# A change to a kernel

A Trainium2 kernel in Tile for eight cores. Each change is traced through the code before it is run; then its result is given, and at the end why.

## The inputs

From the reference program:

~~~python
kernel_name = 'mk_sandwich_d1_jaxref_r8_ecb6a4'
~~~

The reference program's inputs, by name, type and shape, before any split over the cores:

~~~text
L0_attn_x: bfloat16 [16, 256, 256]
L0_attn_in_proj_w: bfloat16 [1288, 256]
L0_attn_conv_w: bfloat16 [768, 4]
L0_attn_conv_b: bfloat16 [768]
L0_attn_dt_bias: bfloat16 [8]
L0_attn_A_log: bfloat16 [8]
L0_attn_D: bfloat16 [8]
L0_attn_norm_w: bfloat16 [512]
L0_attn_out_proj_w: bfloat16 [256, 512]
L0_ffn_gate_w: bfloat16 [64, 256]
L0_ffn_w_gate: bfloat16 [64, 176, 256]
L0_ffn_w_up: bfloat16 [64, 176, 256]
L0_ffn_w_down: bfloat16 [64, 256, 176]
L0_ffn_sh_gate: bfloat16 [352, 256]
L0_ffn_sh_up: bfloat16 [352, 256]
L0_ffn_sh_down: bfloat16 [256, 352]
~~~

## The kernel

This version passes the check below.

~~~python
from contextlib import ExitStack
import concourse.bass as bass
from concourse import mybir
from concourse.kernels.custom_comms import mesh
BF = mybir.dt.bfloat16
F32 = mybir.dt.float32
FP16 = mybir.dt.float16
I16 = mybir.dt.int16
I32 = mybir.dt.int32
U32 = mybir.dt.uint32
AF = mybir.ActivationFunctionType
OP = mybir.AluOpType
AX = mybir.AxisListType
ALLC = ("core_a", "core_b", "hbm")
G8 = [list(range(8))]
EPS = 1e-5
NE = 8
KT = 6
KS = 3
NOV = NE * (KT - KS)
NOV0 = 6
NH = 4
def input_shard_spec():
    return {
        "L0_attn_x": (ALLC, None, None),
        "L0_ffn_w_gate": (ALLC, None, None),
        "L0_ffn_w_up": (ALLC, None, None),
        "L0_ffn_w_down": (ALLC, None, None),
    }
def kernel(tc, ins, outs):
    nc = tc.nc
    V, S, T, P, Y_ = nc.vector, nc.scalar, nc.tensor, nc.gpsimd, nc.sync
    Xd = nc.dram_tensor("Xd", (4096, 256), BF)
    Yd = nc.dram_tensor("Yd", (4096 + 384, 256), BF)
    with tc.sbuf_pool(name="cst", bufs=1) as cst, \
         tc.sbuf_pool(name="wk", bufs=2) as wk, \
         ExitStack() as es_:
        ps_cm = tc.psum_pool(name="ps", bufs=1)
        ps = ps_cm.__enter__()
        at_cm = tc.sbuf_pool(name="at", bufs=1)
        at = at_cm.__enter__()
        nmm = 4
        def pt(shape, dt, tag, bufs):
            return ps.tile(shape, dt, name=tag, tag=tag, bufs=bufs)
        def tp(shape, dt=BF):
            return pt(shape, dt, "tp", 2)
        def mm(shape):
            return pt(shape, F32, "mm", nmm)
        def wtp(shape, dt=BF):
            return pt(shape, dt, "wt", 2)
        x_bf = cst.tile([128, 4, 256], BF, name="x_bf")
        Y_.dma_start(out=x_bf[:], in_=ins["L0_attn_x"][:, :, :].flatten_outer_dims().rearrange("(j p) d -> p j d", p=128))
        win = at.tile([128, 10, 256], BF, name="win")
        wi = ins["L0_attn_in_proj_w"]
        wind = at.tile([8, 256], BF, name="wind")
        cw_b = at.tile([128, 6, 4], BF, name="cw_b")
        cb_b = at.tile([128, 6], BF, name="cb_b")
        nw_b = at.tile([128, 4], BF, name="nw_b")
        hv_b = at.tile([128, 3, 8], BF, name="hv_b")
        with nc.allow_non_contiguous_dma(reason="small vectors"):
            S.dma_start(out=wind[:], in_=wi[1280:1288, :])
            S.dma_start(out=win[:, 8:10, :], in_=wi[1024:1280, :].rearrange("(j p) d -> p j d", p=128))
            for i, nm in enumerate(["L0_attn_dt_bias", "L0_attn_A_log", "L0_attn_D"]):
                Y_.dma_start(out=hv_b[:, i, :], in_=ins[nm][:].partition_broadcast(128))
            S.dma_start(out=win[:, 4:8, :], in_=wi[512:1024, :].rearrange("(j p) d -> p j d", p=128))
            S.dma_start(out=cw_b[:], in_=ins["L0_attn_conv_w"][:, :].rearrange("(j p) k -> p j k", p=128))
            Y_.dma_start(out=cb_b[:], in_=ins["L0_attn_conv_b"][:].rearrange("(j p) -> p j", p=128))
            S.dma_start(out=win[:, 0:4, :], in_=wi[0:512, :].rearrange("(j p) d -> p j d", p=128))
            Y_.dma_start(out=nw_b[:], in_=ins["L0_attn_norm_w"][:].rearrange("(j p) -> p j", p=128))
        nhalf = cst.tile([128, 8], F32, name="nhalf")
        V.memset(nhalf[:], -0.5)
        S.preload_act_table_set("natural_log_exp_and_others")
        def iota(dst, pattern, base=0, cm=0):
            P.iota(dst, pattern=pattern, base=base, channel_multiplier=cm, allow_small_or_imprecise_dtypes=True)
        cmp_ = cst.tile([128, 128], FP16, name="cmp_")
        iota(cmp_[:], [[1, 128]], 0, -1)
        ident_t = cst.tile([128, 128], BF, name="ident_t")
        P.tensor_scalar(ident_t[:], cmp_[:], 0.0, None, op0=OP.is_equal)
        ident = ident_t[:]
        uext_t = cst.tile([128, 256], BF, name="uext_t")
        P.tensor_scalar(uext_t[:, 0:128], cmp_[:], 0.0, None, op0=OP.is_ge)
        V.memset(uext_t[:, 128:256], 1.0)
        uext = uext_t[:]
        triu = uext_t[:, 0:128]
        onesm = uext_t[:, 128:256]
        trilS_t = cst.tile([128, 128], BF, name="trilS_t")
        P.tensor_scalar(trilS_t[:], cmp_[:], 0.0, None, op0=OP.is_lt)
        trilS = trilS_t[:]
        def late_consts():
            triuSh = cst.tile([128, 256], FP16, name="triuSh")
            V.tensor_scalar(triuSh[:, 0:128], cmp_[:], 0.0, -1.0, op0=OP.is_le, op1=OP.mult)
            V.memset(triuSh[:, 128:256], 1.0)
            c_reset = cst.tile([128, 256], F32, name="c_reset")
            iota(c_reset[:], [[0, 8], [1, 32]])
            V.tensor_scalar(c_reset[:], c_reset[:], 0.0, None, op0=OP.is_gt)
            c_lo = cst.tile([128, 1024], I16, name="c_lo")
            iota(c_lo[:], [[1, 32], [0, 32]])
            c_hi = cst.tile([128, 768], I16, name="c_hi")
            iota(c_hi[:], [[1, 24], [0, 32]], -32)
            c_tid = cst.tile([128, 32], FP16, name="c_tid")
            iota(c_tid[:], [[512, 8], [1, 4]], -2048, 4)
            c_sel = cst.tile([32, 512], FP16, name="c_sel")
            iota(c_sel[:], [[-32, 4], [1, 128]], 0, -1)
            V.tensor_scalar(c_sel[:], c_sel[:], 0.0, None, op0=OP.is_equal)
            c_iota_s = cst.tile([128, 6], F32, name="c_iota_s")
            iota(c_iota_s[:], [[128, 6]], 0, 1)
            c_dummy = cst.tile([128, 6], F32, name="c_dummy")
            iota(c_dummy[:, 0:3], [[128, 3]], 4096, 1)
            iota(c_dummy[:, 3:6], [[0, 3]], 4096, 1)
            c_thr = cst.tile([128, 3], F32, name="c_thr")
            iota(c_thr[:], [[128, 3]], 384, 0)
            c_kk = cst.tile([128, 24], F32, name="c_kk")
            iota(c_kk[:], [[0, 8], [1, 3]])
            c_oi = cst.tile([128, 576], BF, name="c_oi")
            iota(c_oi[:], [[1, 24], [0, 24]])
            c_ev = cst.tile([128, 24], BF, name="c_ev")
            iota(c_ev[:], [[1, 8], [0, 3]])
            c_q = cst.tile([128, 24], BF, name="c_q")
            iota(c_q[:], [[1, 24]], -24)
            return triuSh, c_reset, c_lo, c_hi, c_tid, c_sel, c_iota_s, c_dummy, c_thr, c_kk, c_oi, c_ev, c_q
        def ln_stats(src, n, name):
            mv = wk.tile([128, n, 2], F32, name=f"mv_{name}")
            for j in range(n):
                st = wk.tile([128, 6], F32, name=f"st_{name}")
                V.bn_stats(out=st[:], in_=src(j))
                V.bn_aggr(out=mv[:, j, :], in_=st[:])
            return mv
        def rstd_of(var_ap, n, name):
            t = wk.tile([128, n], F32, name=f"rt_{name}")
            V.tensor_scalar(t[:], var_ap, EPS, None, op0=OP.add)
            r = wk.tile([128, n], F32, name=f"rs_{name}")
            P.tensor_tensor(r[:], t[:], nhalf[:, 0:n], op=OP.pow)
            return r
        epst = cst.tile([128, 1], F32, name="epst")
        V.memset(epst[:], EPS)
        def rstd_act(var_ap, n, name, bias=None):
            t = wk.tile([128, n], F32, name=f"rt_{name}")
            S.activation(t[:], var_ap, AF.Ln, bias=epst[:] if bias is None else bias)
            r = wk.tile([128, n], F32, name=f"rs_{name}")
            S.activation(r[:], t[:], AF.Exp, scale=-0.5)
            return r
        xnT = at.tile([128, 2, 512], BF, name="xnT")
        mv1 = ln_stats(lambda j: x_bf[:, j, :], 4, "l1")
        r1 = rstd_of(mv1[:, :, 1], 4, "l1")
        for j in range(4):
            xn = at.tile([128, 256], BF, name="xn", bufs=2)
            xn_i = V.tensor_scalar(xn[:], x_bf[:, j, :], mv1[:, j, 0:1], r1[:, j:j + 1], op0=OP.subtract, op1=OP.mult)
            t = tp([128, 2, 128])
            for kh in range(2):
                T.transpose(t[:, kh, :], xn[:, kh * 128:(kh + 1) * 128], ident)
            (V.tensor_copy if j % 2 else S.copy)(xnT[:, :, j * 128:(j + 1) * 128], t[:])
        def late(ins_):
            tc.add_manual_dep(ins_.ins, xn_i.ins.name, mybir.DependencyInfo(mybir.DependencyClass.Sync, mybir.DependencyReason.DATA), reason="later loads wait until the first ones are in use")
        wo = at.tile([128, 2, 512], BF, name="wo")
        late(Y_.dma_start(out=wo[:], in_=ins["L0_attn_out_proj_w"][:, :].rearrange("(j p) e -> p j e", p=128)))
        gw = cst.tile([64, 256], BF, name="gw")
        late(Y_.dma_start(out=gw[:], in_=ins["L0_ffn_gate_w"][:, :]))
        wgn = cst.tile([88, 8, 2, 256], BF, name="wgn")
        wun = cst.tile([88, 8, 2, 256], BF, name="wun")
        wdn = cst.tile([128, 8, 2, 176], BF, name="wdn")
        late(Y_.dma_start(out=wgn[:], in_=ins["L0_ffn_w_gate"][:, :, :].rearrange("e (a p) d -> p e a d", p=88)))
        late(Y_.dma_start(out=wun[:], in_=ins["L0_ffn_w_up"][:, :, :].rearrange("e (a p) d -> p e a d", p=88)))
        late(Y_.dma_start(out=wdn[:], in_=ins["L0_ffn_w_down"][:, :, :].rearrange("e (a p) f -> p e a f", p=128)))
        sgu = cst.tile([88, 2, 4, 256], BF, name="sgu")
        late(Y_.dma_start(out=sgu[:, 0], in_=ins["L0_ffn_sh_gate"][:, :].rearrange("(j p) d -> p j d", p=88)))
        late(Y_.dma_start(out=sgu[:, 1], in_=ins["L0_ffn_sh_up"][:, :].rearrange("(j p) d -> p j d", p=88)))
        sd = cst.tile([128, 2, 352], BF, name="sd")
        late(Y_.dma_start(out=sd[:], in_=ins["L0_ffn_sh_down"][:, :].rearrange("(j p) f -> p j f", p=128)))
        zt = cst.tile([128, 256], BF, name="zt")
        V.memset(zt[:], 0.0)
        late(Y_.dma_start(out=Yd[:, :].rearrange("(p j) d -> p j d", p=128), in_=zt[:].unsqueeze(1).to_broadcast([128, 35, 256])))
        winT = at.tile([128, 2, 1288], BF, name="winT")
        t = wtp([128, 2, 8])
        for kh in range(2):
            T.transpose(t[:, kh, :], wind[:, kh * 128:(kh + 1) * 128], ident[0:8, 0:8])
        V.tensor_copy(winT[:, :, 1280:1288], t[:])
        def win_t(a, copy):
            t = wtp([128, 2, 2, 128])
            for u in range(2):
                for kh in range(2):
                    T.transpose(t[:, kh, u, :], win[:, a + u, kh * 128:(kh + 1) * 128], ident)
            copy(winT[:, :, a * 128:(a + 2) * 128], t[:].rearrange("p k u c -> p k (u c)"))
        cwf = at.tile([128, 6, 4], F32, name="cwf")
        cbf = at.tile([128, 6], F32, name="cbf")
        hvf = at.tile([128, 3, 8], F32, name="hvf")
        nwf = at.tile([128, 4], F32, name="nwf")
        Dc = at.tile([128, 4], F32, name="Dc")
        with tc.issue_after(xn_i.ins):
            V.tensor_copy(hvf[:], hv_b[:])
        aneg = at.tile([128, 8], F32, name="aneg", bufs=2)
        S.activation(aneg[:], hvf[:, 1, :], AF.Exp)
        m = mm([128, 4, 8])
        for j in range(4):
            for kh in range(2):
                T.matmul(m[:, j, :], xnT[:, kh, j * 128:(j + 1) * 128], winT[:, kh, 1280:1288], start=kh == 0, stop=kh == 1)
        dtv = at.tile([128, 4, 8], F32, name="dtv")
        V.tensor_tensor(dtv[:], m[:], hvf[:, 0, :].unsqueeze(1).to_broadcast([128, 4, 8]), op=OP.add)
        dab = at.tile([128, 4, 8], F32, name="dab")
        V.scalar_tensor_tensor(dab[:], dtv[:], -1.0, dtv[:], op0=OP.mult, op1=OP.min)
        S.activation(dab[:], dab[:], AF.Exp)
        S.activation(dab[:], dab[:], AF.Ln, bias=1.0)
        dt_ = at.tile([128, 4, 8], F32, name="dt_")
        V.scalar_tensor_tensor(dt_[:], dtv[:], 0.0, dab[:], op0=OP.max, op1=OP.add)
        dA = at.tile([128, 4, 8], F32, name="dA")
        V.scalar_tensor_tensor(dA[:], dt_[:], -1.0, aneg[:].unsqueeze(1).to_broadcast([128, 4, 8]), op0=OP.mult, op1=OP.mult)
        dAb = at.tile([128, 4, 8], BF, name="dAb")
        V.tensor_copy(dAb[:], dA[:])
        triD = at.tile([128, 4, 8, 128], BF, name="triD")
        for j in range(4):
            for h in range(8):
                (P if h % 2 else V).tensor_scalar(triD[:, j, h, :], trilS, dA[:, j, h:h + 1], 1.0, op0=OP.mult, op1=OP.mult)
        win_t(8, S.copy)
        with tc.issue_after(xn_i.ins):
            V.tensor_copy(cwf[:], cw_b[:])
            V.tensor_copy(cbf[:], cb_b[:])
            V.tensor_copy(nwf[:], nw_b[:])
            hd = hvf[:, 2, :].rearrange("p (t a) -> p t a", a=2)
            V.tensor_copy(Dc[0:64, :], hd[0:64, :, 0])
            V.tensor_copy(Dc[64:128, :], hd[64:128, :, 1])
        xbc = at.tile([128, 6, 2, 260], BF, name="xbc")
        V.memset(xbc[:, :, :, 0:3], 0.0)
        xcv = at.tile([128, 6, 512], BF, name="xcv")
        diag = at.tile([128, 4, 4, 128], BF, name="diag")
        def in_proj(c, copy):
            m = mm([128, 512])
            for kh in range(2):
                T.matmul(m[:], winT[:, kh, 512 + c * 128:512 + (c + 1) * 128], xnT[:, kh, :], start=kh == 0, stop=kh == 1)
            copy(xbc[:, c, :, 3:259], m[:].rearrange("p (b l) -> p b l", b=2))
        def conv_pe(c, dslot):
            for k in range(4):
                V.tensor_scalar(diag[:, dslot, k, :], ident, cwf[:, c, k:k + 1], None, op0=OP.mult)
            m2 = mm([128, 512])
            for k in range(4):
                T.matmul(m2[:].rearrange("p (b l) -> p b l", b=2), diag[:, dslot, k, :], xbc[:, c, :, k:k + 256], start=k == 0, stop=k == 3)
            return m2
        def conv_v(c, E):
            acc = at.tile([128, 512], F32, name="acc", bufs=3)
            av = acc[:].rearrange("p (b l) -> p b l", b=2)
            E.tensor_scalar(av, xbc[:, c, :, 0:256], cwf[:, c, 0:1], 1.0, op0=OP.mult, op1=OP.mult)
            for k in range(1, 4):
                E.scalar_tensor_tensor(av, xbc[:, c, :, k:k + 256], cwf[:, c, k:k + 1], av, op0=OP.mult, op1=OP.add)
            return acc
        win_t(4, V.tensor_copy)
        win_t(6, S.copy)
        in_proj(4, V.tensor_copy)
        in_proj(5, S.copy)
        in_proj(1, V.tensor_copy)
        in_proj(2, V.tensor_copy)
        M0s, M1s = [], []
        for b in range(2):
            t0, t1 = 2 * b, 2 * b + 1
            M0 = at.tile([128, 8, 256], BF, name="M0", bufs=2)
            M1 = at.tile([128, 8, 128], BF, name="M1", bufs=2)
            M0s.append(M0)
            M1s.append(M1)
            for hp in range(4):
                d = mm([128, 2, 256])
                for a in range(2):
                    h = 2 * hp + a
                    T.matmul(d[:, a, 0:128], triD[:, t0, h, :], triu, start=True, stop=True)
                    T.matmul(d[:, a, 128:256], triD[:, t0, h, :], onesm, start=True, stop=False)
                    T.matmul(d[:, a, 128:256], dAb[:, t1, h:h + 1].to_broadcast([128, 128]), triu, start=False, stop=True)
                S.activation(M0[:, 2 * hp:2 * hp + 2, :], d[:], AF.Exp)
            for hq in range(2):
                d = mm([128, 4, 128])
                for a in range(4):
                    T.matmul(d[:, a, :], triD[:, t1, 4 * hq + a, :], triu, start=True, stop=True)
                last_exp = S.activation(M1[:, 4 * hq:4 * hq + 4, :], d[:], AF.Exp)
        a1 = conv_v(1, V)
        a2 = conv_v(2, V)
        def silu(out, src, **kw):
            with tc.issue_after(last_exp.ins):
                S.activation(out, src, AF.Silu, **kw)
        for c, sl in ((4, 0), (5, 1)):
            m2 = conv_pe(c, sl)
            silu(xcv[:, c, :], m2[:], bias=cbf[:, c:c + 1])
        in_proj(3, S.copy)
        a3 = conv_pe(3, 3)
        silu(xcv[:, 3, :], a3[:], bias=cbf[:, 3:4])
        in_proj(0, S.copy)
        m0 = conv_pe(0, 2)
        silu(xcv[:, 1, :], a1[:], bias=cbf[:, 1:2])
        silu(xcv[:, 0, :], m0[:], bias=cbf[:, 0:1])
        cbms = []
        for b in range(2):
            t0, t1 = 2 * b, 2 * b + 1
            m = mm([128, 384])
            T.matmul(m[:, 0:256], xcv[:, 4, t0 * 128:t0 * 128 + 128], xcv[:, 5, t0 * 128:t0 * 128 + 256], start=True, stop=True)
            T.matmul(m[:, 256:384], xcv[:, 4, t1 * 128:t1 * 128 + 128], xcv[:, 5, t1 * 128:t1 * 128 + 128], start=True, stop=True)
            cbm = at.tile([128, 384], BF, name="cbm", bufs=2)
            V.tensor_tensor(cbm[:, 0:256], m[:, 0:256], uext, op=OP.mult)
            V.tensor_tensor(cbm[:, 256:384], m[:, 256:384], triu, op=OP.mult)
            cbms.append(cbm)
        silu(xcv[:, 2, :], a2[:], bias=cbf[:, 2:3])
        for b in range(2):
            cbm, M0, M1 = cbms[b], M0s[b], M1s[b]
            for hp in range(4):
                V.tensor_tensor(M0[:, 2 * hp:2 * hp + 2, :], M0[:, 2 * hp:2 * hp + 2, :], cbm[:, 0:256].unsqueeze(1).to_broadcast([128, 2, 256]), op=OP.mult)
            for hq in range(2):
                P.tensor_tensor(M1[:, 4 * hq:4 * hq + 4, :], M1[:, 4 * hq:4 * hq + 4, :], cbm[:, 256:384].unsqueeze(1).to_broadcast([128, 4, 128]), op=OP.mult)
        win_t(0, V.tensor_copy)
        win_t(2, V.tensor_copy)
        sz = at.tile([128, 4, 512], BF, name="sz")
        for c in range(4):
            m = mm([128, 512])
            for kh in range(2):
                T.matmul(m[:], winT[:, kh, c * 128:(c + 1) * 128], xnT[:, kh, :], start=kh == 0, stop=kh == 1)
            silu(sz[:, c, :], m[:])
        Xs = at.tile([128, 4, 512], BF, name="Xs")
        for j in range(4):
            t = tp([128, 4, 128])
            for c in range(4):
                T.transpose(t[:, c, :], xcv[:, c, j * 128:(j + 1) * 128], ident)
            V.tensor_tensor(Xs[:, j, :].rearrange("p (h d) -> p h d", h=8), t[:].rearrange("p c (a d) -> p (c a) d", a=2), dt_[:, j, :].unsqueeze(2).to_broadcast([128, 8, 64]), op=OP.mult)
        triuSh, c_reset, c_lo, c_hi, c_tid, c_sel, c_iota_s, c_dummy, c_thr, c_kk, c_oi, c_ev, c_q = late_consts()
        woT = at.tile([128, 4, 256], BF, name="woT")
        yg = at.tile([128, 4, 512], BF, name="yg")
        sq = at.tile([128, 4, 512], BF, name="sq")
        for b in range(2):
            t0, t1 = 2 * b, 2 * b + 1
            M0, M1 = M0s[b], M1s[b]
            for ht in range(4):
                y = mm([128, 256])
                for a in range(2):
                    h = 2 * ht + a
                    yo = y[64 * a:64 * a + 64, :]
                    T.matmul(yo[:, 0:128], Xs[:, t0, h * 64:h * 64 + 64], M0[:, h, 0:128], start=True, stop=True)
                    T.matmul(yo[:, 128:256], Xs[:, t0, h * 64:h * 64 + 64], M0[:, h, 128:256], start=True, stop=False)
                    T.matmul(yo[:, 128:256], Xs[:, t1, h * 64:h * 64 + 64], M1[:, h, :], start=False, stop=True)
                sl = slice(b * 256, b * 256 + 256)
                u = at.tile([128, 256], BF, name="u", bufs=2)
                V.scalar_tensor_tensor(u[:], xcv[:, ht, sl], Dc[:, ht:ht + 1], y[:], op0=OP.mult, op1=OP.add)
                V.tensor_tensor(yg[:, ht, sl], u[:], sz[:, ht, sl], op=OP.mult)
                last_sq = S.activation(sq[:, ht, sl], yg[:, ht, sl], AF.Square)
        with tc.issue_after(last_sq.ins):
            S.preload_act_table_set("natural_log_exp_and_others")
        for c in range(2):
            t = wtp([128, 2, 2, 128])
            for e in range(2):
                for dh in range(2):
                    T.transpose(t[:, e, dh, :], wo[:, dh, (2 * c + e) * 128:(2 * c + e + 1) * 128], ident)
            for e in range(2):
                V.tensor_scalar(woT[:, 2 * c + e, :], t[:, e, :, :].rearrange("p a b -> p (a b)"), nwf[:, 2 * c + e:2 * c + e + 1], None, op0=OP.mult)
        ssp = mm([128, 4])
        for j in range(4):
            for c in range(4):
                T.matmul(ssp[:, j:j + 1], sq[:, c, j * 128:j * 128 + 128], onesm[:, 0:1], start=c == 0, stop=c == 3)
        q = at.tile([128, 4], F32, name="q")
        V.tensor_scalar(q[:], ssp[:], EPS / 512.0, EPS * EPS, op0=OP.mult, op1=OP.add)
        x1 = cst.tile([128, 4, 256], F32, name="x1")
        x1s = cst.tile([128, 4, 256], F32, name="x1s")
        nms = cst.tile([128, 4], F32, name="nms")
        xn2 = cst.tile([128, 4, 256], BF, name="xn2")
        xn2T = cst.tile([128, 2, 512], BF, name="xn2T")
        for jp in range(2):
            o = mm([128, 2, 256])
            for jj in range(2):
                j = 2 * jp + jj
                for c in range(4):
                    last_mm = T.matmul(o[:, jj, :], yg[:, c, j * 128:j * 128 + 128], woT[:, c, :], start=c == 0, stop=c == 3)
            mvo = ln_stats(lambda jj: o[:, jj, :], 2, "o")
            sc = wk.tile([128, 2], F32, name="sc")
            V.tensor_tensor(sc[:], mvo[:, :, 1], q[:, 2 * jp:2 * jp + 2], op=OP.add)
            S.activation(sc[:], sc[:], AF.Ln)
            S.activation(sc[:], sc[:], AF.Exp, scale=-0.5)
            for jj in range(2):
                j = 2 * jp + jj
                V.scalar_tensor_tensor(x1s[:, j, :], o[:, jj, :], sc[:, jj:jj + 1], x_bf[:, j, :], op0=OP.mult, op1=OP.add)
            mv = ln_stats(lambda jj: x1s[:, 2 * jp + jj, :], 2, "l2")
            r2 = rstd_act(mv[:, :, 1], 2, "l2")
            for jj in range(2):
                j = 2 * jp + jj
                V.tensor_scalar(xn2[:, j, :], x1s[:, j, :], mv[:, jj, 0:1], r2[:, jj:jj + 1], op0=OP.subtract, op1=OP.mult)
                t = tp([128, 2, 128])
                for kh in range(2):
                    T.transpose(t[:, kh, :], xn2[:, j, kh * 128:(kh + 1) * 128], ident)
                (V.tensor_copy if j % 2 else S.copy)(xn2T[:, :, j * 128:(j + 1) * 128], t[:])
            V.scalar_tensor_tensor(nms[:, 2 * jp:2 * jp + 2], mvo[:, :, 0], -1.0, sc[:], op0=OP.mult, op1=OP.mult)
        gwT = cst.tile([128, 2, 64], BF, name="gwT")
        t = wtp([128, 2, 64])
        for kh in range(2):
            T.transpose(t[:, kh, :], gw[:, kh * 128:(kh + 1) * 128], ident[0:64, 0:64])
        V.tensor_copy(gwT[:], t[:])
        lg = mm([128, 4, 64])
        for j in range(4):
            for kh in range(2):
                T.matmul(lg[:, j, :], xn2T[:, kh, j * 128:j * 128 + 128], gwT[:, kh, :], start=kh == 0, stop=kh == 1)
        m8 = wk.tile([128, 4, 8], F32, name="m8")
        for j in range(4):
            V.max(out=m8[:, j, :], in_=lg[:, j, :])
        ex = wk.tile([128, 4, 64], F32, name="ex")
        msk = wk.tile([128, 4, 64], F32, name="msk")
        e6 = wk.tile([128, 4, 6], F32, name="e6")
        V.tensor_tensor(e6[:], m8[:, :, 0:6], m8[:, :, 0:1].to_broadcast([128, 4, 6]), op=OP.subtract)
        gate_e6 = S.activation(e6[:], e6[:], AF.Exp)
        V.tensor_tensor(ex[:], lg[:], m8[:, :, 0:1].to_broadcast([128, 4, 64]), op=OP.subtract)
        with tc.issue_after(gate_e6.ins):
            last_gate = S.activation(ex[:], ex[:], AF.Exp)
        with tc.issue_after(last_gate.ins):
            S.preload_act_table(AF.Silu)
        V.tensor_tensor(msk[:], lg[:], m8[:, :, 5:6].to_broadcast([128, 4, 64]), op=OP.is_ge)
        sall = wk.tile([128, 4], F32, name="sall")
        s6 = wk.tile([128, 4], F32, name="s6")
        V.tensor_reduce(s6[:], e6[:], axis=AX.X, op=OP.add)
        V.tensor_reduce(sall[:], ex[:], axis=AX.X, op=OP.add)
        den = wk.tile([128, 4], F32, name="den")
        V.scalar_tensor_tensor(den[:], sall[:], 1e-20, s6[:], op0=OP.mult, op1=OP.add)
        V.reciprocal(den[:], den[:])
        gsend = cst.tile([128, 8, 4, 8], FP16, name="gsend")
        for j in range(4):
            V.scalar_tensor_tensor(gsend[:, :, j, :], ex[:, j, :].rearrange("p (s e) -> p s e", s=8), den[:, j:j + 1], msk[:, j, :].rearrange("p (s e) -> p s e", s=8), op0=OP.mult, op1=OP.mult)
        grecv = cst.tile([128, 8, 4, 8], FP16, name="grecv")
        xdv = Xd[:, :].rearrange("(r p j) d -> p r (j d)", r=8, p=128)
        grv = grecv[:].rearrange("p r j e -> p r (j e)")
        with tc.collective(replica_groups=G8, shared_outs=[grv, xdv], sems=2) as cc:
            s0, s1 = cc.sems
            i0 = cc.remote_dma_broadcast_einops(grv, gsend[:].rearrange("p s j e -> p s (j e)"), remote_sem=s0, rearrange="R P S F -> S P R F")
            i1 = cc.remote_dma_broadcast_einops(xdv, xn2[:].rearrange("p j d -> p (j d)"), remote_sem=s1, repeat="R p f -> S p R f")
            cc.wait_inc(s0, i0, acquire=[grv])
            cc.wait_inc(s1, i1, acquire=[xdv])
        wgu = cst.tile([128, 8, 2, 352], BF, name="wgu")
        wdT = cst.tile([88, 8, 2, 256], BF, name="wdT")
        after_attn = tc.issue_after(last_mm.ins)
        after_attn.__enter__()
        for e in range(8):
            t = wtp([128, 2, 352])
            for g, w in enumerate((wgn, wun)):
                for a in range(2):
                    for kh in range(2):
                        T.transpose(t[:, kh, g * 176 + a * 88:g * 176 + a * 88 + 88], w[:, e, a, kh * 128:(kh + 1) * 128], ident[0:88, 0:88])
            S.copy(wgu[:, e], t[:])
            t = wtp([88, 2, 256])
            for ft in range(2):
                for dh in range(2):
                    T.transpose(t[:, ft, dh * 128:(dh + 1) * 128], wdn[:, e, dh, ft * 88:(ft + 1) * 88], ident)
            S.copy(wdT[:, e], t[:])
        after_attn.__exit__(None, None, None)
        for j in range(4):
            S.activation(x1[:, j, :], x1s[:, j, :], AF.Identity, bias=nms[:, j:j + 1])
        sguT = cst.tile([128, 2, 2, 352], BF, name="sguT")
        sdT = cst.tile([88, 4, 256], BF, name="sdT")
        def shared_t(g):
            if g < 2:
                t = pt([128, 2, 352], BF, "mm", nmm)
                for a in range(4):
                    for kh in range(2):
                        T.transpose(t[:, kh, a * 88:a * 88 + 88], sgu[:, g, a, kh * 128:(kh + 1) * 128], ident[0:88, 0:88])
                S.copy(sguT[:, g], t[:])
                return
            t = pt([88, 4, 256], BF, "mm", nmm)
            for ft in range(4):
                for dh in range(2):
                    T.transpose(t[:, ft, dh * 128:(dh + 1) * 128], sd[:, dh, ft * 88:(ft + 1) * 88], ident)
            S.copy(sdT[:], t[:])
        ysh = cst.tile([128, 4, 256], F32, name="ysh")
        hsT = cst.tile([88, 4, 512], BF, name="hsT")
        def shared_up(f):
            g = mm([88, 512])
            for kh in range(2):
                T.matmul(g[:], sguT[:, 0, kh, f * 88:f * 88 + 88], xn2T[:, kh, :], start=kh == 0, stop=kh == 1)
            u = mm([88, 512])
            for kh in range(2):
                T.matmul(u[:], sguT[:, 1, kh, f * 88:f * 88 + 88], xn2T[:, kh, :], start=kh == 0, stop=kh == 1)
            sg = mo.tile([88, 512], BF, name="sg", bufs=2)
            S.activation(sg[:], g[:], AF.Silu)
            V.tensor_tensor(hsT[:, f, :], sg[:], u[:], op=OP.mult)
        def shared_down(jp):
            o = mm([128, 2, 256])
            for jj in range(2):
                for f in range(4):
                    T.matmul(o[:, jj, :], hsT[:, f, (2 * jp + jj) * 128:(2 * jp + jj + 1) * 128], sdT[:, f, :], start=f == 0, stop=f == 3)
            S.copy(ysh[:, 2 * jp:2 * jp + 2, :], o[:])
        at_cm.__exit__(None, None, None)
        ps_cm.__exit__(None, None, None)
        ps = es_.enter_context(tc.psum_pool(name="psm", bufs=1, reuse_waits="tile"))
        nmm = 2
        mo = es_.enter_context(tc.sbuf_pool(name="mo", bufs=1, reuse_waits="tile"))
        mk = cst.tile([128, 8, 32], FP16, name="mk")
        V.tensor_scalar(mk[:].rearrange("p e (r j) -> p e r j", r=8), grecv[:].rearrange("p r j e -> p e r j"), 0.0, None, op0=OP.is_gt)
        gm = cst.tile([128, 8, 32], FP16, name="gm")
        S.copy(gm[:].rearrange("p e (r j) -> p e r j", r=8), grecv[:].rearrange("p r j e -> p e r j"))
        mkf = mk[:].rearrange("p e j -> p (e j)")
        pf = mm([128, 2, 256])
        T.matmul(pf[:, 1, :], triuSh[:, 128:256], mkf, start=True, stop=True)
        T.matmul(pf[:, 0, :], triuSh[:, 0:128], mkf, start=True, stop=True)
        inc = cst.tile([128, 8, 32], F32, name="inc")
        V.tensor_tensor_scan(inc[:].rearrange("p e j -> p (e j)"), c_reset[:], pf[:, 1, :], 0.0, op0=OP.mult, op1=OP.add)
        pos = mo.tile([128, 256], F32, name="pos")
        V.tensor_tensor(pos[:], pf[:, 0, :], inc[:].rearrange("p e j -> p (e j)"), op=OP.add)
        posi = mo.tile([128, 256], I32, name="posi")
        V.scalar_tensor_tensor(posi[:], pos[:], -1024.0, mkf, op0=OP.add, op1=OP.mult)
        lohi32 = mo.tile([128, 2, 256], I32, name="lohi32")
        V.tensor_scalar(lohi32[:, 1], posi[:], 5, None, op0=OP.arith_shift_right)
        V.tensor_scalar(lohi32[:, 0], posi[:], 31, None, op0=OP.bitwise_and)
        lohi = cst.tile([128, 2, 8, 32], I16, name="lohi")
        V.tensor_copy(lohi[:].rearrange("p a e j -> p a (e j)"), lohi32[:])
        wsl = cst.tile([128, 8, 6], F32, name="wsl")
        gid = cst.tile([128, 8, 6], I32, name="gid")
        sid = cst.tile([128, 8, 6], I32, name="sid")
        pk = cst.tile([128, 3, 25], I32, name="pk")
        P.memset(pk[:, :, 24:25], 0)
        V.tensor_copy(pk[:, 1, 24:25], c_dummy[:, 0:1])
        oei = cst.tile([128, 49], I32, name="oei")
        def build(e):
            phi = mo.tile([128, 24, 32], FP16, name="phi", bufs=2)
            V.tensor_tensor(phi[:], lohi[:, 1, e, :].unsqueeze(1).to_broadcast([128, 24, 32]), c_hi[:].rearrange("p (a j) -> p a j", a=24), op=OP.is_equal)
            plo = mo.tile([128, 32, 32], FP16, name="plo", bufs=2)
            V.tensor_tensor(plo[:], lohi[:, 0, e, :].unsqueeze(1).to_broadcast([128, 32, 32]), c_lo[:].rearrange("p (a j) -> p a j", a=32), op=OP.is_equal)
            vv = mo.tile([128, 2, 24, 32], FP16, name="vv", bufs=2)
            V.tensor_tensor(vv[:, 0], phi[:], c_tid[:].unsqueeze(1).to_broadcast([128, 24, 32]), op=OP.mult)
            V.tensor_tensor(vv[:, 1], phi[:], gm[:, e, :].unsqueeze(1).to_broadcast([128, 24, 32]), op=OP.mult)
            lb = pt([128, 64], F32, "wt", 1)
            lp = lb[0:32, 0:48]
            for J in range(32):
                T.matmul(lp, plo[:, :, J], vv[:, :, :, J].rearrange("p v h -> p (v h)"), start=J == 0, stop=J == 31)
            ls = mo.tile([32, 48], FP16, name="ls", bufs=2)
            V.tensor_copy(ls[:], lp)
            l2 = lb[:, 48:60]
            lsv = ls[:].rearrange("p (v k q) -> p v k q", v=2, q=4)
            for qq in range(4):
                T.matmul(l2.rearrange("p (v k) -> p v k", v=2), c_sel[:, qq * 128:(qq + 1) * 128], lsv[:, :, :, qq], start=qq == 0, stop=qq == 3)
            V.tensor_scalar(gid[:, e, :], l2[:, 0:6], 2048.0, None, op0=OP.add)
            V.tensor_copy(wsl[:, e, :], l2[:, 6:12])
            srel = mo.tile([128, 6], F32, name="srel", bufs=2)
            V.scalar_tensor_tensor(srel[:], l2[:, 0:6], 2048.0, c_dummy[:], op0=OP.add, op1=OP.subtract)
            val = mo.tile([128, 6], F32, name="val", bufs=2)
            V.tensor_scalar(val[:], c_iota_s[:], inc[:, e, 31:32], None, op0=OP.is_lt)
            V.tensor_tensor(srel[:], srel[:], val[:], op=OP.mult)
            V.tensor_tensor(sid[:, e, :], srel[:], c_dummy[:], op=OP.add)
            S.copy(pk[:, 0, 3 * e:3 * e + 3], gid[:, e, 3:6])
            S.copy(pk[:, 1, 3 * e:3 * e + 3], sid[:, e, 3:6])
            S.copy(pk[:, 2, 3 * e:3 * e + 3].bitcast(F32), wsl[:, e, 3:6])
        def number_overflow():
            ntot = inc[:, :, 31]
            og = mo.tile([128, 8, 3], F32, name="og")
            V.tensor_tensor(og[:], ntot.unsqueeze(2).to_broadcast([128, 8, 3]), c_thr[:].unsqueeze(1).to_broadcast([128, 8, 3]), op=OP.is_gt)
            ovt = mo.tile([128, 8], F32, name="ovt")
            V.tensor_reduce(ovt[:], og[:], axis=AX.X, op=OP.add)
            ovi = mo.tile([128, 8], F32, name="ovi")
            one8 = mo.tile([128, 8], F32, name="one8")
            V.memset(one8[:], 1.0)
            V.tensor_tensor_scan(ovi[:], one8[:], ovt[:], 0.0, op0=OP.mult, op1=OP.add)
            ovx = mo.tile([128, 8], F32, name="ovx")
            V.tensor_tensor(ovx[:], ovi[:], ovt[:], op=OP.subtract)
            oix = mo.tile([128, 8, 3], F32, name="oix")
            V.tensor_tensor(oix[:], c_kk[:].rearrange("p (e k) -> p e k", k=3), ovx[:].unsqueeze(2).to_broadcast([128, 8, 3]), op=OP.add)
            V.scalar_tensor_tensor(oix[:], oix[:], 1.0, og[:], op0=OP.add, op1=OP.mult)
            oib = mo.tile([128, 24], BF, name="oib")
            V.tensor_scalar(oib[:], oix[:].rearrange("p e k -> p (e k)"), -1.0, None, op0=OP.add)
            osel = mo.tile([128, 24, 24], BF, name="osel")
            V.tensor_tensor(osel[:], oib[:].unsqueeze(1).to_broadcast([128, 24, 24]), c_oi[:].rearrange("p (i q) -> p i q", i=24), op=OP.is_equal)
            oe = mo.tile([128, 49], F32, name="oe")
            for i, c in enumerate((c_ev, c_q)):
                otmp = mo.tile([128, 24, 24], BF, name="otmp")
                V.tensor_tensor(otmp[:], osel[:], c[:].unsqueeze(1).to_broadcast([128, 24, 24]), op=OP.mult)
                V.tensor_reduce(oe[:, 24 * i:24 * i + 24], otmp[:], axis=AX.X, op=OP.add)
            V.tensor_scalar(oe[:, 24:48], oe[:, 24:48], 24.0, None, op0=OP.add)
            V.tensor_copy(oe[:, 48:49], ovi[:, 7:8])
            V.tensor_copy(oei[:], oe[:])
        def gather(gidx):
            gx = mo.tile([128, 256], BF, name="gx", bufs=10)
            P.indirect_dma_start(out=gx[:], out_offset=None, in_=Xd[:, :], in_offset=bass.IndirectOffsetOnAxis(ap=gidx.bitcast(U32), axis=0), bounds_check=4095, oob_is_err=False)
            return gx
        last_tr = [None]
        def compute(gx, wcol, wg_ap, wd_ap, i):
            t = tp([128, 2, 128])
            for kh in range(2):
                T.transpose(t[:, kh, :], gx[:, kh * 128:(kh + 1) * 128], ident)
            xT = mo.tile([128, 2, 128], BF, name="xT", bufs=3)
            V.tensor_copy(xT[:], t[:])
            gu = mm([128, 352])
            for kh in range(2):
                T.matmul(gu[:], xT[:, kh, :], wg_ap[:, kh, :], start=kh == 0, stop=kh == 1)
            sg = mo.tile([128, 176], BF, name="sgi", bufs=3)
            S.activation(sg[:], gu[:, 0:176], AF.Silu)
            h = mo.tile([128, 176], BF, name="hh", bufs=3)
            V.tensor_tensor(h[:], sg[:], gu[:, 176:352], op=OP.mult)
            t = pt([88, 2, 128], BF, "tph", 2)
            for ft in range(2):
                last_tr[0] = T.transpose(t[:, ft, :], h[:, ft * 88:(ft + 1) * 88], ident)
            hT = mo.tile([88, 2, 128], BF, name="hT", bufs=3)
            V.tensor_copy(hT[:], t[:])
            eo = pt([128, 256], F32, "eo", 1)
            for ft in range(2):
                T.matmul(eo[:], hT[:, ft, :], wd_ap[:, ft, :], start=ft == 0, stop=ft == 1)
            es = mo.tile([128, 256], BF, name="es", bufs=8)
            S.activation(es[:], eo[:], AF.Copy, scale=wcol)
            return es
        def scatter(es, sidx):
            return P.indirect_dma_start(out=Yd[:, :], out_offset=bass.IndirectOffsetOnAxis(ap=sidx.bitcast(U32), axis=0), in_=es[:], in_offset=None, compute_op=OP.add, oob_is_err=True)
        def ov_load(i):
            sp = [mybir.EngineType.SP]
            qv = nc.values_load(oei[0:1, 24 + i:25 + i], engines=sp, min_val=0, max_val=24)
            pko = mo.tile([128, 3], I32, name="pko", bufs=8)
            Y_.dma_start(out=pko[:], in_=pk[:, :, bass.ds(qv, 1)].rearrange("p a b -> p (a b)"))
            ev = nc.values_load(oei[0:1, i:i + 1], engines=sp, min_val=0, max_val=7)
            wg = mo.tile([128, 1, 704], BF, name="wgs", bufs=3)
            Y_.dma_start(out=wg[:], in_=wgu[:, bass.ds(ev, 1)].rearrange("p e k c -> p e (k c)"))
            wd = mo.tile([88, 1, 512], BF, name="wds", bufs=3)
            Y_.dma_start(out=wd[:], in_=wdT[:, bass.ds(ev, 1)].rearrange("p e k c -> p e (k c)"))
            return pko, wg[:, 0].rearrange("p (k c) -> p k c", k=2), wd[:, 0].rearrange("p (k c) -> p k c", k=2)
        ovl = {}
        def g_of(it):
            kind, a, k = it
            if kind == "b":
                return gather(gid[:, a, k:k + 1])
            ovl[a] = ov_load(a)
            return gather(ovl[a][0][:, 0:1])
        def c_of(it, gx, i):
            kind, a, k = it
            if kind == "b":
                return compute(gx, wsl[:, a, k:k + 1], wgu[:, a], wdT[:, a], i)
            pko, wg, wd = ovl[a]
            return compute(gx, pko[:, 2:3].bitcast(F32), wg, wd, i)
        def s_of(it, es):
            kind, a, k = it
            return scatter(es, sid[:, a, k:k + 1] if kind == "b" else ovl[a][0][:, 1:2])
        def ov_item(i):
            it = ("o", i, 0)
            s_of(it, c_of(it, g_of(it), i))
        base = [[("b", e, k) for k in range(KS)] for e in range(NE)]
        ovs = [[("o", i, 0)] for i in range(NOV0)]
        stages = base[0:4] + [ovs[0], ovs[1], base[4], ovs[2], ovs[3], base[5], ovs[4], ovs[5], base[6], base[7]]
        shared = [lambda g=g: shared_t(g) for g in range(3)] + [lambda f=f: shared_up(f) for f in range(4)] + [lambda jp=jp: shared_down(jp) for jp in range(2)]
        order = [it for st in stages for it in st]
        built = set()
        def need(it):
            if it[0] == "b" and it[1] not in built:
                built.add(it[1])
                build(it[1])
            if it[0] == "o" and "o" not in built:
                built.add("o")
                for e in range(NE):
                    if e not in built:
                        built.add(e)
                        build(e)
        with tc.manual_schedule(engines={mybir.EngineType.Pool}):
            LEAD = 6
            gq = {}
            nxt = 0
            def issue(n):
                nonlocal nxt
                for _ in range(n):
                    if nxt < len(order):
                        need(order[nxt])
                        gq[order[nxt]] = g_of(order[nxt])
                        nxt += 1
            issue(LEAD)
            number_overflow()
            for si, st in enumerate(stages):
                for e in range(2 * si + 2, min(NE, 2 * si + 4)):
                    need(("b", e, 0))
                if 3 <= si < 12:
                    with tc.issue_after(last_tr[0].ins):
                        shared[si - 3]()
                ess = [c_of(it, gq[it], i) for i, it in enumerate(st)]
                done = []
                for it, es in zip(st, ess):
                    sc_i = s_of(it, es)
                    for o in done:
                        tc.declare_no_dep(sc_i.ins, o.ins, reason="tiles of one expert add to distinct rows")
                    done.append(sc_i)
                issue(3 if si < 3 else 2)
        nov = nc.values_load(oei[0:1, 48:49], min_val=0, max_val=24)
        with tc.If(nov > NOV0):
            for i in range(NOV0, 8):
                ov_item(i)
            with tc.If(nov > 8):
                for i in range(8, 12):
                    ov_item(i)
                with tc.If(nov > 12):
                    for i in range(12, NOV):
                        ov_item(i)
        S.preload_act_table_set("natural_log_exp_and_others")
        JH = 4 // NH
        HD = JH * 256
        ydv = Yd[0:4096, :].rearrange("(s p j) d -> p s j d", s=8, p=128)
        yall = [mo.tile([128, 8, HD], BF, name=f"yall{h}") for h in range(NH)]
        with tc.collective(replica_groups=G8, shared_outs=[y[:] for y in yall], sems=NH) as cc:
            incs = []
            for h in range(NH):
                incs.append(cc.remote_dma_broadcast_einops(yall[h][:], ydv[:, :, h * JH:(h + 1) * JH, :].rearrange("p s j d -> p s (j d)"), remote_sem=cc.sems[h], rearrange="R P S F -> S P R F"))
            for h in range(NH):
                cc.wait_inc(cc.sems[h], incs[h], acquire=[yall[h][:]])
        fin = [cst.tile([128, JH, 256], BF, name=f"fin{h}") for h in range(NH)]
        for h in range(NH):
            m = mm([128, HD])
            for r in range(8):
                T.matmul(m[:], ident, yall[h][:, r, :], start=r == 0, stop=r == 7)
            f = mo.tile([128, JH, 256], F32, name="f", bufs=2)
            V.tensor_tensor(f[:].rearrange("p a d -> p (a d)"), m[:], ysh[:, JH * h:JH * h + JH, :].rearrange("p a d -> p (a d)"), op=OP.add)
            mv = ln_stats(lambda jj: f[:, jj, :], JH, "f")
            r3 = rstd_act(mv[:, :, 1], JH, "f")
            for jj in range(JH):
                V.tensor_scalar(f[:, jj, :], f[:, jj, :], mv[:, jj, 0:1], r3[:, jj:jj + 1], op0=OP.subtract, op1=OP.mult)
                V.tensor_tensor(fin[h][:, jj, :], f[:, jj, :], x1[:, JH * h + jj, :], op=OP.add)
        out = outs[0][:, :, :].flatten_outer_dims().rearrange("(r j p) d -> p r j d", r=8, p=128)
        oall = [mo.tile([128, 8, HD], BF, name=f"oall{h}") for h in range(NH)]
        with tc.collective(replica_groups=G8, shared_outs=[o[:] for o in oall], sems=NH) as cc:
            incs = []
            for h in range(NH):
                incs.append(cc.remote_dma_broadcast_einops(oall[h][:], fin[h][:].rearrange("p j d -> p (j d)"), remote_sem=cc.sems[h], repeat="R p f -> S p R f"))
            for h in range(NH):
                cc.wait_inc(cc.sems[h], incs[h], acquire=[oall[h][:]])
        for h in range(NH):
            ov = oall[h][:].rearrange("p r (j d) -> p r j d", j=JH)
            for j in range(JH):
                (Y_ if h % 2 == 0 else S).dma_start(out=out[:, :, h * JH + j, :], in_=ov[:, :, j, :])
~~~

## The check

Each version is built for the chip and then run in the instruction-level simulator with its race detector on. The run must end, and the outputs must be finite and agree with the reference within bounds. A version can fail by a data race, a semaphore race, a deadlock, NaN or inf, wrong values, a read of memory that it has not written, or a refusal by the build. The simulator fills memory that was never written with NaN and refuses most reads of bytes that still belong to an earlier tile. Tile gives a tile its slot at its first write; tiles of one tag take their slots in the order in which the code first writes them, while other ready work may be reordered; a deadlock over slots is found when the kernel is built. The race detector takes semaphore waits and drains, with what follows from them, as order. Queue order serves between TensorE's matmuls and transposes, except in the row-tile case below; on another engine it does not order a compute instruction's write after an earlier compute instruction's read, whatever the distance. It also counts as data races, when nothing orders them, two engines on one PSUM bank and 32-partition quadrant, reads included; two matmuls from different row tiles of one tiling mode into one bank and quadrant; and two Pool instructions in which different Q7 cores both read or both write the same 16 partitions, the cores being counted from each operand's start partition. A wait on an engine's compute instruction covers its earlier compute instructions. Most reads of SBUF or PSUM bytes last written under another tensor's name are refused, padding included.

## Change 1, to the kernel above

~~~diff
--- before.py
+++ after.py
@@ -86,6 +86,7 @@
         trilS_t = cst.tile([128, 128], BF, name="trilS_t")
         P.tensor_scalar(trilS_t[:], cmp_[:], 0.0, None, op0=OP.is_lt)
         trilS = trilS_t[:]
+        c_par = cst.tile([128, 48], F32, name="c_par")
         def late_consts():
             triuSh = cst.tile([128, 256], FP16, name="triuSh")
             V.tensor_scalar(triuSh[:, 0:128], cmp_[:], 0.0, -1.0, op0=OP.is_le, op1=OP.mult)
@@ -93,14 +94,18 @@
             c_reset = cst.tile([128, 256], F32, name="c_reset")
             iota(c_reset[:], [[0, 8], [1, 32]])
             V.tensor_scalar(c_reset[:], c_reset[:], 0.0, None, op0=OP.is_gt)
-            c_lo = cst.tile([128, 1024], I16, name="c_lo")
-            iota(c_lo[:], [[1, 32], [0, 32]])
-            c_hi = cst.tile([128, 768], I16, name="c_hi")
-            iota(c_hi[:], [[1, 24], [0, 32]], -32)
+            c_lo = cst.tile([128, 128], I16, name="c_lo")
+            iota(c_lo[:], [[1, 64], [0, 2]])
+            c_hi = cst.tile([128, 384], I16, name="c_hi")
+            iota(c_hi[:], [[1, 12], [0, 32]], -16)
             c_tid = cst.tile([128, 32], FP16, name="c_tid")
             iota(c_tid[:], [[512, 8], [1, 4]], -2048, 4)
-            c_sel = cst.tile([32, 512], FP16, name="c_sel")
-            iota(c_sel[:], [[-32, 4], [1, 128]], 0, -1)
+            c_sel = cst.tile([128, 512], FP16, name="c_sel")
+            iota(c_sel[:], [[-128, 2], [1, 2], [2, 128]], 0, -1)
+            c_par_i = cst.tile([128, 48], I32, name="c_par_i")
+            P.iota(c_par_i[:], pattern=[[1, 2], [0, 24]], base=0, channel_multiplier=1)
+            V.tensor_scalar(c_par_i[:], c_par_i[:], 1, None, op0=OP.bitwise_and)
+            V.tensor_scalar(c_par[:], c_par_i[:], 0.0, None, op0=OP.is_equal)
             V.tensor_scalar(c_sel[:], c_sel[:], 0.0, None, op0=OP.is_equal)
             c_iota_s = cst.tile([128, 6], F32, name="c_iota_s")
             iota(c_iota_s[:], [[128, 6]], 0, 1)
@@ -209,6 +214,7 @@
         for j in range(4):
             for h in range(8):
                 (P if h % 2 else V).tensor_scalar(triD[:, j, h, :], trilS, dA[:, j, h:h + 1], 1.0, op0=OP.mult, op1=OP.mult)
+        dgD = at.tile([128, 4, 128], BF, name="dgD")
         win_t(8, S.copy)
         with tc.issue_after(xn_i.ins):
             V.tensor_copy(cwf[:], cw_b[:])
@@ -306,6 +312,8 @@
             for kh in range(2):
                 T.matmul(m[:], winT[:, kh, c * 128:(c + 1) * 128], xnT[:, kh, :], start=kh == 0, stop=kh == 1)
             silu(sz[:, c, :], m[:])
+        for c in range(4):
+            P.tensor_scalar(dgD[:, c, :], ident, Dc[:, c:c + 1], 1.0, op0=OP.mult, op1=OP.mult)
         Xs = at.tile([128, 4, 512], BF, name="Xs")
         for j in range(4):
             t = tp([128, 4, 128])
@@ -320,17 +328,15 @@
             t0, t1 = 2 * b, 2 * b + 1
             M0, M1 = M0s[b], M1s[b]
             for ht in range(4):
+                sl = slice(b * 256, b * 256 + 256)
                 y = mm([128, 256])
+                T.matmul(y[:], dgD[:, ht, :], xcv[:, ht, sl], start=True, stop=False)
                 for a in range(2):
                     h = 2 * ht + a
                     yo = y[64 * a:64 * a + 64, :]
-                    T.matmul(yo[:, 0:128], Xs[:, t0, h * 64:h * 64 + 64], M0[:, h, 0:128], start=True, stop=True)
-                    T.matmul(yo[:, 128:256], Xs[:, t0, h * 64:h * 64 + 64], M0[:, h, 128:256], start=True, stop=False)
+                    T.matmul(yo[:, 0:256], Xs[:, t0, h * 64:h * 64 + 64], M0[:, h, 0:256], start=False, stop=False)
                     T.matmul(yo[:, 128:256], Xs[:, t1, h * 64:h * 64 + 64], M1[:, h, :], start=False, stop=True)
-                sl = slice(b * 256, b * 256 + 256)
-                u = at.tile([128, 256], BF, name="u", bufs=2)
-                V.scalar_tensor_tensor(u[:], xcv[:, ht, sl], Dc[:, ht:ht + 1], y[:], op0=OP.mult, op1=OP.add)
-                V.tensor_tensor(yg[:, ht, sl], u[:], sz[:, ht, sl], op=OP.mult)
+                V.tensor_tensor(yg[:, ht, sl], y[:], sz[:, ht, sl], op=OP.mult)
                 last_sq = S.activation(sq[:, ht, sl], yg[:, ht, sl], AF.Square)
         with tc.issue_after(last_sq.ins):
             S.preload_act_table_set("natural_log_exp_and_others")
@@ -490,8 +496,8 @@
         posi = mo.tile([128, 256], I32, name="posi")
         V.scalar_tensor_tensor(posi[:], pos[:], -1024.0, mkf, op0=OP.add, op1=OP.mult)
         lohi32 = mo.tile([128, 2, 256], I32, name="lohi32")
-        V.tensor_scalar(lohi32[:, 1], posi[:], 5, None, op0=OP.arith_shift_right)
-        V.tensor_scalar(lohi32[:, 0], posi[:], 31, None, op0=OP.bitwise_and)
+        V.tensor_scalar(lohi32[:, 1], posi[:], 6, None, op0=OP.arith_shift_right)
+        V.tensor_scalar(lohi32[:, 0], posi[:], 63, None, op0=OP.bitwise_and)
         lohi = cst.tile([128, 2, 8, 32], I16, name="lohi")
         V.tensor_copy(lohi[:].rearrange("p a e j -> p a (e j)"), lohi32[:])
         wsl = cst.tile([128, 8, 6], F32, name="wsl")
@@ -502,23 +508,24 @@
         V.tensor_copy(pk[:, 1, 24:25], c_dummy[:, 0:1])
         oei = cst.tile([128, 49], I32, name="oei")
         def build(e):
-            phi = mo.tile([128, 24, 32], FP16, name="phi", bufs=2)
-            V.tensor_tensor(phi[:], lohi[:, 1, e, :].unsqueeze(1).to_broadcast([128, 24, 32]), c_hi[:].rearrange("p (a j) -> p a j", a=24), op=OP.is_equal)
-            plo = mo.tile([128, 32, 32], FP16, name="plo", bufs=2)
-            V.tensor_tensor(plo[:], lohi[:, 0, e, :].unsqueeze(1).to_broadcast([128, 32, 32]), c_lo[:].rearrange("p (a j) -> p a j", a=32), op=OP.is_equal)
-            vv = mo.tile([128, 2, 24, 32], FP16, name="vv", bufs=2)
-            V.tensor_tensor(vv[:, 0], phi[:], c_tid[:].unsqueeze(1).to_broadcast([128, 24, 32]), op=OP.mult)
-            V.tensor_tensor(vv[:, 1], phi[:], gm[:, e, :].unsqueeze(1).to_broadcast([128, 24, 32]), op=OP.mult)
+            phi = mo.tile([128, 12, 32], FP16, name="phi", bufs=2)
+            V.tensor_tensor(phi[:], lohi[:, 1, e, :].unsqueeze(1).to_broadcast([128, 12, 32]), c_hi[:].rearrange("p (a j) -> p a j", a=12), op=OP.is_equal)
+            plo = mo.tile([128, 16, 64, 2], FP16, name="plo", bufs=2)
+            V.tensor_tensor(plo[:], lohi[:, 0, e, :].rearrange("p (j i) -> p j i", i=2).unsqueeze(2).to_broadcast([128, 16, 64, 2]), c_lo[:].rearrange("p (a i) -> p a i", i=2).unsqueeze(1).to_broadcast([128, 16, 64, 2]), op=OP.is_equal)
+            vv = mo.tile([128, 2, 12, 32], FP16, name="vv", bufs=2)
+            V.tensor_tensor(vv[:, 0], phi[:], c_tid[:].unsqueeze(1).to_broadcast([128, 12, 32]), op=OP.mult)
+            V.tensor_tensor(vv[:, 1], phi[:], gm[:, e, :].unsqueeze(1).to_broadcast([128, 12, 32]), op=OP.mult)
             lb = pt([128, 64], F32, "wt", 1)
-            lp = lb[0:32, 0:48]
-            for J in range(32):
-                T.matmul(lp, plo[:, :, J], vv[:, :, :, J].rearrange("p v h -> p (v h)"), start=J == 0, stop=J == 31)
-            ls = mo.tile([32, 48], FP16, name="ls", bufs=2)
-            V.tensor_copy(ls[:], lp)
+            lp = lb[:, 0:48]
+            for J in range(0, 32, 2):
+                T.matmul(lp.rearrange("p (j h) -> p j h", j=2), plo[:, J // 2].rearrange("p l i -> p (l i)"), vv[:, :, :, J:J + 2].rearrange("p v h j -> p j (v h)"), start=J == 0, stop=J == 30)
+            ls = mo.tile([128, 48], FP16, name="ls", bufs=2)
+            V.tensor_tensor(ls[:], lp, c_par[:], op=OP.mult)
             l2 = lb[:, 48:60]
-            lsv = ls[:].rearrange("p (v k q) -> p v k q", v=2, q=4)
-            for qq in range(4):
-                T.matmul(l2.rearrange("p (v k) -> p v k", v=2), c_sel[:, qq * 128:(qq + 1) * 128], lsv[:, :, :, qq], start=qq == 0, stop=qq == 3)
+            lsv = ls[:].rearrange("p (j v k q) -> p j v k q", j=2, v=2, q=2)
+            for i in range(4):
+                qq, jj = i // 2, i % 2
+                T.matmul(l2.rearrange("p (v k) -> p v k", v=2), c_sel[:, i * 128:(i + 1) * 128], lsv[:, jj, :, :, qq], start=i == 0, stop=i == 3)
             V.tensor_scalar(gid[:, e, :], l2[:, 0:6], 2048.0, None, op0=OP.add)
             V.tensor_copy(wsl[:, e, :], l2[:, 6:12])
             srel = mo.tile([128, 6], F32, name="srel", bufs=2)
@@ -646,14 +653,15 @@
                         gq[order[nxt]] = g_of(order[nxt])
                         nxt += 1
             issue(LEAD)
-            number_overflow()
             for si, st in enumerate(stages):
-                for e in range(2 * si + 2, min(NE, 2 * si + 4)):
-                    need(("b", e, 0))
                 if 3 <= si < 12:
                     with tc.issue_after(last_tr[0].ins):
                         shared[si - 3]()
                 ess = [c_of(it, gq[it], i) for i, it in enumerate(st)]
+                for e in range(2 * si + 2, min(NE, 2 * si + 4)):
+                    need(("b", e, 0))
+                if si == 1:
+                    number_overflow()
                 done = []
                 for it, es in zip(st, ess):
                     sc_i = s_of(it, es)
@@ -671,7 +679,7 @@
                 with tc.If(nov > 12):
                     for i in range(12, NOV):
                         ov_item(i)
-        S.preload_act_table_set("natural_log_exp_and_others")
+        S.preload_act_table(AF.Sqrt)
         JH = 4 // NH
         HD = JH * 256
         ydv = Yd[0:4096, :].rearrange("(s p j) d -> p s j d", s=8, p=128)
@@ -690,7 +698,10 @@
             f = mo.tile([128, JH, 256], F32, name="f", bufs=2)
             V.tensor_tensor(f[:].rearrange("p a d -> p (a d)"), m[:], ysh[:, JH * h:JH * h + JH, :].rearrange("p a d -> p (a d)"), op=OP.add)
             mv = ln_stats(lambda jj: f[:, jj, :], JH, "f")
-            r3 = rstd_act(mv[:, :, 1], JH, "f")
+            sd3 = wk.tile([128, JH], F32, name="sd3")
+            S.activation(sd3[:], mv[:, :, 1], AF.Sqrt, bias=epst[:])
+            r3 = wk.tile([128, JH], F32, name="r3")
+            V.reciprocal(r3[:], sd3[:])
             for jj in range(JH):
                 V.tensor_scalar(f[:, jj, :], f[:, jj, :], mv[:, jj, 0:1], r3[:, jj:jj + 1], op0=OP.subtract, op1=OP.mult)
                 V.tensor_tensor(fin[h][:, jj, :], f[:, jj, :], x1[:, JH * h + jj, :], op=OP.add)
~~~

### Trace

1. Hunks, in order.
 - `c_par` [128,48] F32 is declared in `cst`.
 - `late_consts`: `c_lo` is [128,128], `c_hi` [128,384] with base -16, `c_sel` [128,512] with a three-level iota; `c_par_i` I32 is new and `c_par` is written.
 - `dgD` [128,4,128] BF is declared in `at` and written on Pool after the `sz` loop.
 - y loop: a diagonal matmul opens the bank, the others take start=False, and `u` is removed.
 - Shift 5 becomes 6 and mask 31 becomes 63.
 - `build`: new `phi`, `plo`, `vv`, `lp`, `ls`, and a four-matmul selection.
 - Stage loop: builds move after the computes, and `number_overflow()` moves to si == 1.
 - Tail: the Sqrt table, `sd3`, `r3`, `V.reciprocal`.

2. `c_par`: who writes it before `V.tensor_tensor(ls[:], lp, c_par[:], op=OP.mult)`? `late_consts()` is called before the y loop, and it runs `P.iota(c_par_i[:], pattern=[[1, 2], [0, 24]], base=0, channel_multiplier=1)`. The value at (p, j, x) is p + j. Masked with 1 and compared with 0 it gives 1 where p and j have equal parity. All 48 columns and 128 partitions are written. The and is int32 in place, the same kind of operation as the mask on `posi`, and the result goes to F32 under the name `c_par`. That operand is initialized.

3. `c_sel`: column (q, j, m) holds -128q + j + 2m - p, and equality with 0 selects p = 2m + j - 128q. The magnitude stays at or below 255, exact in FP16. Slice i has q = i//2 and j = i%2, matching `qq, jj = i // 2, i % 2`. For i=0: m = 0..63 takes p = 0,2,..,126. For i=1: p = 1,3,..,127. For i=2: m = 64..127 takes p = 2(m-64). For i=3 the odd rows go to m = 64..127. Every output row is covered once per parity.

4. Position split: `posi` is (pos-1024) for a chosen token and 0 otherwise. Slot 0 gives -1024 >> 6 = -16, the first `c_hi` value. Slot 767 gives -257, whose shift is -5 and whose mask is 63; `c_hi` ends at -16+11 = -5. Slot 768 gives -4, not matched. An unchosen token gives hi 0, not matched. The range of 768 slots is as before (24 × 32 = 12 × 64).

5. `plo` [128,16,64,2]: the first operand is `lohi` seen as (j 16, i 2) with a zero step over 64; the second is `c_lo` seen as (a 64, i 2) with a zero step over 16. `c_lo` at (a, i) equals a. Is the operand rank legal? Each has at most three free dims beside the partition dim. The Trainium skill's DVE state page names the tensor-tensor layout as three 3-D patterns, and its SBUF page keeps the partition count apart from the step/num pairs, so three free dims fit. Element (j, l, i) tests whether token column J = 2j+i has lo = l.

6. The J loop, J=0: the stationary `plo[:, 0]` flattens to 128 columns (l i). The moving `vv[:, :, :, 0:2]` becomes (j 2, (v h) 24); v steps 384 = 12×32, so (v h) merges. The output is [128,2,24], 48 columns. J=14 uses `plo[:, 7]` and columns 14,15. J=30 uses `plo[:, 15]`, with stop set. Row 2l+i, column (j, v, h) sums the products of token column 2n+i's lo with token column 2n+j's value. Only i = j is wanted, and the mask zeroes the rest, which are finite sums. Kept entries hold one token each, as ids up to ±2048 or FP16 gates, so `ls` is exact.

7. Selection: `lsv` index h = 2k + q. The output m = 64q + lo, column k, is slot 128k + 64q + lo = 64h + lo. That agrees with the split in step 4 and with `c_iota_s` of 128k + p. Summing over jj adds the two parities, of which at most one is non-zero. `gid` adds 2048, giving 0 for an empty slot as tid -2048... correction: an empty slot yields 0, so `gid` is 2048, a valid row, as in the earlier layout; `val` then sends its scatter to the dummy rows.

8. Bank of `lb`: `lp` fills columns 0:48 and `l2` 48:60 of one bank. The start=True of `l2` clears bits over all four quadrants, as the PSUM page of the Trainium skill says, but data stays. Could it meet a pending `lp` group or a Vector read? The `l2` matmuls read `ls`, which is written from `lp`, so the group and that read have finished. Vector reads `l2` alone afterwards. The mask multiply has one PSUM input and one SBUF input.

9. `dgD`: `P.tensor_scalar(dgD[:, c, :], ident, Dc[:, c:c + 1], 1.0, ...)` has only SBUF operands, all starting at partition 0. `Dc` was written in both halves, and its values come from BF `hv_b`, so the BF diagonal rounds nothing. All four c precede the y loop, whose largest index is ht = 3.

10. The y bank, b=0, ht=0: `T.matmul(y[:], dgD[:, ht, :], xcv[:, ht, sl], start=True, stop=False)` clears and sets bits on 256 columns and 128 partitions, leaving D[p]·x[p,n]. For a=0, partitions 0:64 then take start=False over 0:256, accumulating on set bits; t1 adds to 128:256. For a=1 the same happens on 64:128. No second first_mm clears anything. The merged `M0[:, h, 0:256]` covers exactly the two former halves. b=1, ht=3 uses sl 256:512, t0=2, t1=3 alike.

11. Do these matmuls race? Every contraction runs over 128 partitions from partition 0, so no second row tile exists. The outputs differ only in column tile, and the TensorE page has matmuls complete in program order. No stop=True matmul writes columns 0:128; the PSUM page measures last_mm as having no effect on hardware, and Vector's read is synchronised after the last matmul, which leaves open how the simulator treats the stop flag. `V.tensor_tensor(yg[:, ht, sl], y[:], sz[:, ht, sl])` takes one PSUM input. `u` has no other reader, so its removal orphans nothing.

12. Stage loop. `issue(6)` builds 0 and 1 and gathers base[0], base[1]. si=0: compute base[0], build 2 and 3, scatter, gather base[2]. si=1: compute base[1], build 4 and 5, `number_overflow()`, gather base[3]. si=2: compute base[2], build 6 and 7, then issue order[12..14] = ovs0, ovs1, base[4][0]. Does `ov_load(0)` find `oei` and `pk` written? Yes: `oei` came at si=1 and all eight builds now precede this issue. At si=3 `last_tr[0]` is set by earlier computes.

13. Slot deadlock: `build` has no Pool instruction, so the manual Pool sequence is unchanged: gathers, scatters, gathers. `lb` alone uses "wt" in the later pool. Computes at si=0 wait on gathers already issued from build 0. No tile waits on a later build, so no cycle forms.

14. Space: `plo` grows 4096 bytes over two buffers; `phi` and `vv` shrink 1536 and 3072. In `at`, `dgD` takes 1024 and `u` gave back 1024. `cst` shrinks through `c_lo` and `c_hi`.

15. Tail: Sqrt of var + EPS with `epst`, then an fp32 reciprocal on Vector, the form the ScalarE page recommends instead of Rsqrt. A wrong table would give silent garbage, but that page says a back-end pass loads the set before an activation that needs it, and `S.preload_act_table(AF.Sqrt)` asks for it. `sd3` and `r3` are [128,1], fully written before use. Measured sqrt error of tens of ULP is negligible.

16. Weighing: no fault came out of the index work, the written bits, the Pool order or the tail. The riskiest new access is the accumulation of the 64-partition matmuls onto `y`, closed by the full-width start=True matmul preceding them in TensorE order; next is the parity mask, closed by `c_par` together with `c_sel`. Residual doubt lies in an unseen builder limit on operand rank or on an unclosed stop flag. The forecast is a pass.

Verdict before the run: it passes the check (chance of passing: 86 in 100).

### Result

The version passed the check.

## Why change 1 passed

A near version produced NaN or inf:

~~~text
concourse.bass_interp.WorkerFailure: Worker process crashed during simulation: 1 (exit code 1)
Worker 1 raised bass_rust.NonfiniteError: ls_1065 has 1 nonfinite elements, 0.06510416666666666%
~~~

From that version to this one:

~~~diff
--- before.py
+++ after.py
@@ -87,4 +87,5 @@
         P.tensor_scalar(trilS_t[:], cmp_[:], 0.0, None, op0=OP.is_lt)
         trilS = trilS_t[:]
+        c_par = cst.tile([128, 48], F32, name="c_par")
         def late_consts():
             triuSh = cst.tile([128, 256], FP16, name="triuSh")
@@ -102,4 +103,8 @@
             c_sel = cst.tile([128, 512], FP16, name="c_sel")
             iota(c_sel[:], [[-128, 2], [1, 2], [2, 128]], 0, -1)
+            c_par_i = cst.tile([128, 48], I32, name="c_par_i")
+            P.iota(c_par_i[:], pattern=[[1, 2], [0, 24]], base=0, channel_multiplier=1)
+            V.tensor_scalar(c_par_i[:], c_par_i[:], 1, None, op0=OP.bitwise_and)
+            V.tensor_scalar(c_par[:], c_par_i[:], 0.0, None, op0=OP.is_equal)
             V.tensor_scalar(c_sel[:], c_sel[:], 0.0, None, op0=OP.is_equal)
             c_iota_s = cst.tile([128, 6], F32, name="c_iota_s")
@@ -516,5 +521,5 @@
                 T.matmul(lp.rearrange("p (j h) -> p j h", j=2), plo[:, J // 2].rearrange("p l i -> p (l i)"), vv[:, :, :, J:J + 2].rearrange("p v h j -> p j (v h)"), start=J == 0, stop=J == 30)
             ls = mo.tile([128, 48], FP16, name="ls", bufs=2)
-            V.tensor_copy(ls[:], lp)
+            V.tensor_tensor(ls[:], lp, c_par[:], op=OP.mult)
             l2 = lb[:, 48:60]
             lsv = ls[:].rearrange("p (j v k q) -> p j v k q", j=2, v=2, q=2)
~~~

The place most easily broken is the doubled `lp`. Row 2l+i, column (j, v, h) also sums the cases i ≠ j: a column of one parity supplies `plo`, its neighbour supplies `vv`. An unchosen token has `posi` 0, so its lo is 0, and `c_lo` matches it in rows l = 0. There, each chosen token of block h whose neighbour is unchosen adds its id. One block has 64 slots and ids reach -2048, so the bound is 64 × 2048 = 131072, above FP16's largest value 65504; each token's id is distinct, and 33 ids averaging -2000 (66000 in magnitude) already pass it.

`V.tensor_tensor(ls[:], lp, c_par[:], op=OP.mult)` multiplies the F32 sum by 0 before the FP16 write. Kept entries (i = j) are safe: an unchosen token's hi 0 matches nothing in `c_hi`.

The near version wrote `V.tensor_copy(ls[:], lp)`, and its message names a nonfinite element in `ls_1065`, which fits; the row is not printed. Its percentage is 1 in 1536, although `ls` has 6144 elements; the message does not explain this. `c_sel` alone would drop finite wrong-parity sums, but zero times inf is NaN. The rule comes from the code's FP16 dtype and the message.

The y bank holds because one full start=True matmul precedes the accumulating ones.

On a chip. No chip run of this version is shown, and a pass in the simulator leaves that open.

The trace in hindsight. Step 15 misstates the ScalarE page: for Rsqrt that page names VectorE's reciprocal followed by a Sqrt ACTIVATE, while this code takes the Sqrt first and the reciprocal after; the slip does not touch the outcome. No other step states a falsehood. Step 6 decides the case with "the mask zeroes the rest, which are finite sums". They are finite in F32 PSUM, but the trace never bounds them against the FP16 `ls`: up to 131072 against 65504. Step 16 names the mask only as second risk, without that reason; by step 3's own mapping `c_sel` already discards the wrong parity, so the mask's needed work is keeping `ls` finite. The result settles the simulator-side doubts on operand rank and stop flags.

To carry over. When one matmul is widened so that it also forms unwanted cross terms, bound those terms against the dtype of the copy out of PSUM, including sentinel values such as an unchosen token's lo of 0: a later selection by zeros does not remove an inf.
